# A change to a kernel

A Trainium2 kernel in Tile. Each change is traced through the code before it is run; then its result is given, and at the end why.

## The inputs

From the reference program:

~~~python
kernel_name = 'mk_sandwich_d2_jaxref_r4_e142e5'
~~~

The reference program's inputs, by name, type and shape:

~~~text
L0_attn_x: float32 [4, 1024, 256]
L0_attn_Wq: float32 [256, 256]
L0_attn_Wk: float32 [256, 256]
L0_attn_Wv: float32 [256, 256]
L0_attn_proj: float32 [256, 64]
L0_ffn_gate_w: float32 [8, 256]
L0_ffn_w_gate: float32 [8, 256, 352]
L0_ffn_w_up: float32 [8, 256, 352]
L0_ffn_w_down: float32 [8, 352, 256]
L0_ffn_sw_gate: float32 [256, 704]
L0_ffn_sw_up: float32 [256, 704]
L0_ffn_sw_down: float32 [704, 256]
L1_attn_Wq: float32 [256, 1024]
L1_attn_Wk: float32 [256, 1024]
L1_attn_Wv: float32 [256, 1024]
L1_attn_Wo: float32 [1024, 256]
L1_ffn_ln1_g: float32 [256]
L1_ffn_ln1_b: float32 [256]
L1_ffn_Wqkv: float32 [256, 768]
L1_ffn_Wproj: float32 [256, 256]
L1_ffn_ln2_g: float32 [256]
L1_ffn_ln2_b: float32 [256]
L1_ffn_Wgate: float32 [256, 8]
L1_ffn_W1: float32 [8, 256, 1024]
L1_ffn_b1: float32 [8, 1024]
L1_ffn_W2: float32 [8, 1024, 256]
L1_ffn_b2: float32 [8, 256]
~~~

## The kernel

This version passes the check below. Parts that the changes do not touch are left out, as marked.

~~~python
import math
from contextlib import ExitStack
import concourse.bass as bass
import concourse.tile as tile
from concourse import mybir
# ... lines 6 to 11 stand in the diff
AX = mybir.AxisListType
PSUM = bass.MemoryType.PSUM
DRAM = bass.MemoryType.DRAM
P = 128
D = 256
NC = D // P
B = 4
L = 1024
TPB = L // P
NT = B * TPB
EPS = 1e-5
PF = 64
E = 8
# ... lines 25 to 28 left out
H4, HD4 = 16, 16
F4 = 1024
CAP = 1024
SLOTS = E * CAP
ROWS = SLOTS + P
MASK = -(2.0**100)
def chunks(width):
    return [(i, min(P, width - i * P)) for i in range((width + P - 1) // P)]
class Ctx:
    def __init__(self, ctx, tc):
        self.tc, self.nc = tc, tc.nc
# ... lines 40 to 62 stand in the diff
        if self.turn:
            self.nc.vector.tensor_copy(out, in_)
        else:
            self.nc.scalar.copy(out, in_)
    def stats(self, rows, kept=""):
        nc, n = self.nc, len(rows)
        st = self.small.tile([P, TPB, 6], F32, tag="st", name="st")
        mv = self.small.tile([P, TPB, 2], F32, tag="mv" + kept, name="mv")
        ve = self.small.tile([P, TPB], F32, tag="ve", name="ve")
        rstd = self.small.tile([P, TPB], F32, tag="rstd" + kept, name="rstd")
        for j, row in enumerate(rows):
            nc.vector.bn_stats(st[:, j, :], row)
            nc.vector.bn_aggr(mv[:, j, :], st[:, j, :])
        nc.vector.tensor_scalar(ve[:, :n], mv[:, :n, 1], EPS, None, ALU.add)
        nc.gpsimd.tensor_tensor(rstd[:, :n], ve[:, :n], self.mhalf[:, :n], ALU.pow)
        return mv, rstd
    def normalise(self, out, in_, st, j):
        mv, rstd = st
        self.nc.vector.tensor_scalar(
            out, in_, mv[:, j, 0:1], rstd[:, j : j + 1], ALU.subtract, ALU.mult
        )
    def add_normalised(self, x, rows, pool):
        st = self.stats(rows)
        for j, row in enumerate(rows):
            t = pool.tile([P, D], F32, tag="lnout", name="lnout", bufs=3)
            self.normalise(t, row, st, j)
            self.nc.gpsimd.tensor_tensor(x[j], x[j], t, ALU.add)
    def transposed(self, out, rows, affine=None):
        nc = self.nc
        for c in range(NC):
            for j in range(0, len(rows), 4):
                n = min(4, len(rows) - j)
                ps = self.tr("ps_t")
                for k in range(n):
                    nc.tensor.transpose(
                        ps[:, k * P : (k + 1) * P],
                        rows[j + k][:, c * P : (c + 1) * P],
                        self.ident,
                    )
                to = out[:, c, j * P : (j + n) * P]
                if affine is None:
                    self.copy(to, ps[:, : n * P])
                else:
                    g, b = affine
                    nc.vector.tensor_scalar(
# ... lines 108 to 125 stand in the diff
        nc.vector.tensor_reduce(m, lg, AX.X, ALU.max)
        nc.vector.tensor_tensor(lg, lg, self.wide(m), ALU.subtract)
        sc = small.tile([P, TPB, E], F32, tag="sc", name="sc")
        nc.scalar.activation(sc, lg, AF.Exp)
        s = small.tile([P, TPB], F32, tag="lgs", name="lgs")
        nc.vector.tensor_reduce(s, sc, AX.X, ALU.add)
        nc.vector.reciprocal(s, s)
        nc.vector.tensor_tensor(sc, sc, self.wide(s), ALU.mult)
        return sc
    @staticmethod
    def wide(a):
        return a.unsqueeze(2).to_broadcast([P, TPB, E])
    def top(self, sc):
        nc, small = self.nc, self.small
        m = small.tile([P, TPB], F32, tag="topm", name="topm")
        nc.vector.tensor_reduce(m, sc, AX.X, ALU.max)
        eq = small.tile([P, TPB, E], F32, tag="topeq", name="topeq")
        nc.vector.tensor_tensor(eq, sc, self.wide(m), ALU.is_equal)
        nc.vector.tensor_tensor(eq, eq, self.rev, ALU.mult)
        r = small.tile([P, TPB], F32, tag="topr", name="topr")
        nc.vector.tensor_reduce(r, eq, AX.X, ALU.max)
        oh = small.tile([P, TPB, E], F32, tag="oh", name="oh", bufs=6)
        nc.vector.tensor_tensor(oh, self.rev, self.wide(r), ALU.is_equal)
        return oh
    def top2(self, sc):
        first = self.top(sc)
        rest = self.small.tile([P, TPB, E], F32, tag="rest", name="rest")
        self.nc.vector.scalar_tensor_tensor(rest, first, -2.0, sc, ALU.mult, ALU.add)
        return first, self.top(rest)
    def causal_heads(self, pool, i, heads, step, out, after=None):
        nc = self.nc
        n, G = (i + 1) * P, len(heads)
        live = {}
        def scores():
            ps = self.big("ps_s")
            for g, (qT, kT, _) in enumerate(heads):
                for c in range(0, n, 512):
                    w = min(512, n - c)
                    to = ps[:, g * step + c : g * step + c + w]
                    nc.tensor.matmul(to, qT, kT[:, c : c + w], start=True, stop=True)
            s3 = ps[:, : G * step].rearrange("p (g s) -> p g s", g=G)
            last = s3[:, :, n - P : n]
            nc.vector.tensor_tensor(
                last, last, self.mask.unsqueeze(1).to_broadcast([P, G, P]), ALU.add
            )
            nm = self.small.tile([P, 4], F32, tag="nm", name="nm", bufs=4)
            nc.vector.tensor_reduce(nm[:, :G], s3[:, :, :n], AX.X, ALU.max, negate=True)
            e = live["e"] = pool.tile([P, L], F32, tag="e", name="e", bufs=3)
            for g in range(G):
                nc.scalar.activation(
                    e[:, g * n : (g + 1) * n], s3[:, g, :n], AF.Exp, bias=nm[:, g : g + 1]
                )
        def turn():
            e = live.pop("e")
            eT = live["eT"] = pool.tile([P, L], F32, tag="eT", name="eT", bufs=2)
            for c in range(0, G * n, 512):
                w = min(512, G * n - c)
                pt = self.tr("ps_eT")
                for j in range(0, w, P):
                    nc.tensor.transpose(pt[:, j : j + P], e[:, c + j : c + j + P], self.ident)
                self.copy(eT[:, c : c + w], pt[:, :w])
        def values():
            eT = live.pop("eT")
            for g, (_, _, v) in enumerate(heads):
                for t in range(i + 1):
                    at = (g * (i + 1) + t) * P
                    nc.tensor.matmul(
                        out(g), eT[:, at : at + P], v(t), start=(t == 0), stop=(t == i)
                    )
        self.pipe.push(scores, turn, values, after)
class Pipe:
    def __init__(self):
        self.ahead, self.after = [], []
    def push(self, scores, turn, values, after):
        first = self.ahead.pop(0) if len(self.ahead) == 2 else None
# ... lines 201 to 206 left out
    def end(self, group):
        _, values, after = group
# ... lines 209 to 215 left out
    def flush(self):
        for group in self.ahead:
            group[0]()
            self.end(group)
        self.ahead = []
        self.settle()
# ... lines 222 to 225 left out
class LinearAttention:
# ... lines 227 to 248 left out
    def features(self, out, ps, n):
        nc = self.k.nc
        rows = out.shape[0]
# ... lines 252 to 255 left out
    def batch(self, x, b):
        k, nc, pool = self.k, self.k.nc, self.pool
        mq, mk = self.m
        rows = [x[:, b * TPB + j, :] for j in range(TPB)]
        st = k.stats(rows)
# ... lines 261 to 263 left out
        xT = pool.tile([P, NC, L], F32, tag="xT", name="xT", bufs=2)
        k.transposed(xT, [xn[:, j, :] for j in range(TPB)])
        qT = pool.tile([PF, L], F32, tag="qf", name="qf", bufs=1)
        ps = k.big("ps_q")
# ... lines 268 to 275 left out
        ps = k.acc("ps_k")
# ... lines 277 to 284 left out
        ps = k.acc("ps_kx")
# ... lines 286 to 296 left out
        ps = k.acc("ps_kv")
# ... lines 298 to 304 left out
        for j in range(TPB):
# ... lines 306 to 312 left out
            nc.scalar.activation(y[:, j, :], ps[:, :D], AF.Copy, scale=z)
        k.add_normalised(rows, [y[:, j, :] for j in range(TPB)], pool)
class SwigluMoe:
    GROUP = 4
    def __init__(self, k, pool, gateT, w_gate, w_up, w_down, sw_gate, sw_up, sw_down):
        nc = k.nc
        self.k, self.pool = k, pool
        self.gate = per_chunk(nc, pool, gateT, "gateT")
# ... lines 321 to 326 left out
        parts += [(w_gate[e], w_up[e], w_down[e]) for e in range(E)]
        full = F2 // P
        for e, (wg, wu, wd) in enumerate(parts):
            g = per_chunk(nc, pool, wg, f"w_gate{e}")
            u = per_chunk(nc, pool, wu, f"w_up{e}")
            d = pool.tile([P, len(chunks(F2)), D], F32, name=f"w_down{e}")
# ... lines 333 to 336 left out
            self.experts.append((g, u, d))
    def batch(self, x, b):
        k, nc, pool = self.k, self.k.nc, self.pool
        rows = [x[:, b * TPB + j, :] for j in range(TPB)]
        st = k.stats(rows)
        xn = pool.tile([P, TPB, D], F32, tag="xn", name="xn2", bufs=2)
        for j in range(TPB):
# ... lines 344 to 352 stand in the diff
        nc.vector.tensor_reduce(s, comb, AX.X, ALU.add)
        nc.vector.tensor_scalar(s, s, 1e-20, None, ALU.add)
        nc.vector.reciprocal(s, s)
        nc.vector.tensor_tensor(comb, comb, k.wide(s), ALU.mult)
        nc.vector.tensor_scalar(comb, comb, ROUTE_SCALE, None, ALU.mult)
        G, W = self.GROUP, self.GROUP * P
        for g0 in range(0, TPB, G):
            cols = slice(g0 * P, g0 * P + W)
            y = pool.tile([P, G, D], F32, tag="y2", name="y2", bufs=2)
            parts = chunks(F2)
            for e, (wg, wu, wd) in enumerate(self.experts):
                hT = pool.tile([P, len(parts), W], F32, tag="hT", name="hT", bufs=2)
                for f, n in parts:
                    ps = k.big("ps_gu")
                    for half, w in ((0, wg), (1, wu)):
                        for c in range(NC):
                            nc.tensor.matmul(
                                ps[:n, half * 512 : half * 512 + W],
                                w[:, c, f * P : f * P + n],
                                xT[:, c, cols],
                                start=(c == 0), stop=(c == NC - 1),
# ... lines 374 to 376 left out
                    nc.vector.tensor_tensor(hT[:n, f, :], sg[:n], ps[:n, 512 : 512 + W], ALU.mult)
                for t0 in range(0, G, 2):
                    ps = k.acc("ps_y")
                    for t in (t0, t0 + 1):
                        to = ps[:, (t - t0) * D : (t - t0 + 1) * D]
# ... lines 382 to 401 left out
class CausalAttention:
    NP = H3 // 2
# ... lines 404 to 412 left out
    def run(self, x):
        todo = [(b, hp) for b in range(B) for hp in range(self.NP)]
        self.start(x, 0)
        ready = self.project(0)
        for n, (b, hp) in enumerate(todo):
            qT, kT, v = ready
            for i in range(TPB):
                if i == TPB // 2 and n + 1 < len(todo):
                    if todo[n + 1][1] == 0:
                        self.start(x, b + 1)
                    ready = self.project(todo[n + 1][1])
                self.tile(x, b, hp, i, qT, kT, v)
        self.k.pipe.flush()
    def start(self, x, b):
        k, pool = self.k, self.pool
        rows = [x[:, b * TPB + j, :] for j in range(TPB)]
        st = k.stats(rows)
        xn = pool.tile([P, TPB, D], F32, tag="xn", name="xn3", bufs=2)
        for j in range(TPB):
            k.normalise(xn[:, j, :], rows[j], st, j)
        self.xT = pool.tile([P, NC, L], F32, tag="xT", name="xT3", bufs=2)
        k.transposed(self.xT, [xn[:, j, :] for j in range(TPB)])
        self.xn[b] = xn
    def project(self, hp):
        k, nc, pool, xT = self.k, self.k.nc, self.pool, self.xT
# ... lines 438 to 455 left out
        ps = k.big("ps_v")
# ... lines 457 to 469 left out
    def tile(self, x, b, hp, i, qT, kT, v):
        k, nc, pool = self.k, self.k.nc, self.pool
        live = {}
        def out(a):
            if "o" not in live:
                po = k.acc("ps_o")
                live["o"] = po[:, : 2 * (HD3 + 1)].rearrange("p (a d) -> p a d", a=2)
            return live["o"][:, a, :]
        def after():
            o3 = live.pop("o")
            r = k.small.tile([P, 2], F32, tag="r3", name="r3")
            nc.vector.reciprocal(r, o3[:, :, HD3])
            o = pool.tile([P, 2, HD3], F32, tag="o", name="o", bufs=2)
            nc.vector.tensor_tensor(
                o, o3[:, :, :HD3], r.unsqueeze(2).to_broadcast([P, 2, HD3]), ALU.mult
            )
            pt = k.tr("ps_oT")
            nc.tensor.transpose(pt[:, :P], o.rearrange("p a d -> p (a d)"), k.ident)
            if hp == 0 and i == 0:
                self.oT = pool.tile([P, self.NP, L], F32, tag="oT", name="oT", bufs=1)
            k.copy(self.oT[:, hp, i * P : (i + 1) * P], pt[:, :P])
            if hp == self.NP - 1 and i == TPB - 1:
                self.finish(x, b)
        heads = [
            (
                qT[a * HD3 : (a + 1) * HD3, i * P : (i + 1) * P],
                kT[a * HD3 : (a + 1) * HD3, :],
                lambda t, a=a: v[:, t, a, :],
            )
            for a in range(2)
        ]
        if i < 4:
            k.causal_heads(pool, i, heads, 512, out, after)
        else:
            k.causal_heads(pool, i, heads[:1], (i + 1) * P, out)
            k.causal_heads(pool, i, heads[1:], (i + 1) * P, lambda g: out(1), after)
    def finish(self, x, b):
        k, nc = self.k, self.k.nc
        xn = self.xn.pop(b)
        for j in range(TPB):
            ps = k.tr("ps_wo")
            for hp in range(self.NP):
                nc.tensor.matmul(
                    ps[:, :D], self.oT[:, hp, j * P : (j + 1) * P], self.wo[:, hp, :],
                    start=(hp == 0), stop=(hp == self.NP - 1),
                )
            nc.vector.tensor_tensor(xn[:, j, :], ps[:, :D], xn[:, j, :], ALU.add)
        rows = [x[:, b * TPB + j, :] for j in range(TPB)]
        k.add_normalised(rows, [xn[:, j, :] for j in range(TPB)], self.pool)
class RopeBlock:
# ... lines 520 to 525 stand in the diff
        self.keep = keep
        self.affine1 = self.pair_of(w["ln1_g"], w["ln1_b"], "ln1")
        self.affine2 = self.pair_of(w["ln2_g"], w["ln2_b"], "ln2")
        self.wgate = per_chunk(nc, keep, w["Wgate"], "wgate")
        self.xa = keep.tile([P, NT, D], F32, name="xa")
        self.dest = keep.tile([P, NT, 2], I32, name="dest")
        self.gates = keep.tile([P, NT, 2], F32, name="gates")
        dram = ctx.enter_context(tc.tile_pool(name="slots", bufs=1, space=DRAM))
# ... lines 534 to 547 stand in the diff
        self.sin = pool.tile([P, TPB, 4, HD4 // 2], F32, name="sin")
        nc.sync.dma_start(self.cos, w["cos"])
        nc.sync.dma_start(self.sin, w["sin"])
        self.upto = pool.tile([P, P], F32, name="upto")
        make_upper_triangular(nc, self.upto, 1.0, diag=True)
        self.ones = pool.tile([P, P], F32, name="ones")
        nc.gpsimd.memset(self.ones, 1.0)
        first = pool.tile([P, TPB, E], I32, name="first_i")
        nc.gpsimd.iota(first, pattern=[[0, TPB], [CAP, E]], base=-1, channel_multiplier=0)
        self.first = pool.tile([P, TPB, E], F32, name="first_f")
        nc.vector.tensor_copy(self.first, first)
        none = pool.tile([P, 1], I32, name="none_i")
        nc.gpsimd.iota(none, pattern=[[0, 1]], base=SLOTS, channel_multiplier=1)
        self.none = pool.tile([P, 1], F32, name="none_f")
# ... lines 562 to 572 stand in the diff
            t = self.keep.tile([P, NC], F32, name=f"{name}_{s}")
            with self.k.nc.allow_non_contiguous_dma(reason="a vector over partitions"):
                self.k.nc.sync.dma_start(t, src.rearrange("(c p) -> p c", p=P))
            out.append(t)
# ... lines 577 to 603 stand in the diff
            ALU.mult,
        )
        qk = qkv[:, :, : 2 * HD4].rearrange("p h (a s d) -> p h a s d", a=2, s=2)
        sin = self.sin[:, n].rearrange("p (a s) d -> p a s d", a=2)
        for s in range(2):
            nc.gpsimd.tensor_tensor(
                tb[:, :, :, s, :], qk[:, :, :, 1 - s, :],
# ... lines 611 to 724 stand in the diff
                before[:, j, :], ps[:, w + (j - 1) * E : w + j * E], before[:, j - 1, :], ALU.add
            )
        self.seen = pool.tile([P, E], F32, tag="seen", name="seen", bufs=2)
# ... lines 728 to 739 stand in the diff
            out = small.tile([P, TPB], F32, tag=name, name=name)
            nc.vector.tensor_tensor(t, values, oh, ALU.mult)
            nc.vector.tensor_reduce(out, t, AX.X, ALU.add)
            return out
        for i, oh in enumerate((first, second)):
            at = slice(b * TPB, (b + 1) * TPB)
            c = pick(count, oh, "pc")
            s = pick(slot, oh, "ps")
            g = pick(sc, oh, "pg")
            nc.vector.tensor_scalar(c, c, float(CAP), None, ALU.is_le)
            nc.vector.tensor_tensor(self.gates[:, at, i], g, c, ALU.mult)
            nc.vector.tensor_scalar(s, s, self.none, None, ALU.subtract)
            nc.vector.tensor_tensor(s, s, c, ALU.mult)
            nc.vector.tensor_scalar(self.dest[:, at, i], s, self.none, None, ALU.add)
        for j in range(TPB):
            for i in range(2):
                nc.gpsimd.indirect_dma_start(
                    out=self.slots_in,
# ... lines 758 to 760 left out
                    in_=t2[:, j, :],
                    in_offset=None,
                )
def gelu_experts(k, block, w, out, x):
# ... lines 765 to 768 left out
    with ExitStack() as ctx:
# ... lines 770 to 778 left out
        for e in range(E):
# ... lines 780 to 788 left out
            xT = pool.tile([P, NC, CAP], F32, tag="xT", name="xT4", bufs=2)
            k.transposed(xT, [xin[:, s, :] for s in range(nslot)], block.affine2)
            hT = pool.tile([P, nf, CAP], F32, tag="hT", name="hTe", bufs=1)
# ... lines 792 to 802 left out
            for s in range(nslot):
# ... lines 804 to 809 left out
                nc.vector.tensor_tensor(y[:, s, :], ps[:, :D], b2[:, e, :], ALU.add)
            nc.scalar.dma_start(
                block.slots_out[e * CAP : (e + 1) * CAP, :].rearrange("(s p) d -> p s d", p=P), y
            )
        G = 4
        for n0 in range(0, NT, G):
            rows = []
            for n in range(n0, n0 + G):
                row = block.xa[:, n, :]
                for i in range(2):
                    t = pool.tile([P, D], F32, tag="got", name="got", bufs=6)
                    nc.gpsimd.indirect_dma_start(
                        out=t,
                        out_offset=None,
                        in_=block.slots_out,
                        in_offset=bass.IndirectOffsetOnAxis(ap=block.dest[:, n, i : i + 1], axis=0),
                    )
                    nc.vector.scalar_tensor_tensor(
                        row, t, block.gates[:, n, i : i + 1], row, ALU.mult, ALU.add
                    )
                rows.append(row)
            k.add_normalised([x[:, n, :] for n in range(n0, n0 + G)], rows, pool)
            nc.sync.dma_start(out[:, n0 : n0 + G, :], x[:, n0 : n0 + G, :])
@with_exitstack
def sandwich(ctx, tc, w, out):
    nc = tc.nc
    k = Ctx(ctx, tc)
    x = k.const.tile([P, NT, D], F32, name="x")
    src = w["x"].rearrange("b (n p) d -> p (b n) d", p=P)
# ... lines 839 to 845 stand in the diff
            w["sw_gate"], w["sw_up"], w["sw_down"],
        )
        lin.batch(x, 0)
        for b in range(B):
# ... lines 850 to 863 stand in the diff
    inv = f(1.0) / np.power(f(10000.0), np.arange(0, HD4, 2, dtype=f) / f(HD4))
    ang = np.arange(L, dtype=f)[:, None] * inv
    sin, cos = np.sin(ang), np.cos(ang)
    s = f(1.0 / math.sqrt(HD4))
    tables = (
# ... lines 869 to 871 left out
    return [
        np.ascontiguousarray(t.reshape(TPB, P, 4, HD4 // 2).transpose(1, 0, 2, 3)) for t in tables
# ... lines 874 to 923 left out
~~~

## The check

Each version is built for the chip and then run in the instruction-level simulator with its race detector on. The run must end, and the outputs must be finite and agree with the reference within bounds. A version can fail by a data race, a semaphore race, a deadlock, NaN or inf, wrong values, a read of memory that it has not written, or a refusal by the build. The simulator fills memory that was never written with NaN and refuses most reads of bytes that still belong to an earlier tile. Tile gives a tile its slot at its first write; tiles of one tag take their slots in the order in which the code first writes them, while other ready work may be reordered; a deadlock over slots is found when the kernel is built. The race detector takes semaphore waits and drains, with what follows from them, as order. Queue order serves between TensorE's matmuls and transposes, except in the row-tile case below; on another engine it does not order a compute instruction's write after an earlier compute instruction's read, whatever the distance. It also counts as data races, when nothing orders them, two engines on one PSUM bank and 32-partition quadrant, reads included; two matmuls from different row tiles of one tiling mode into one bank and quadrant; and two Pool instructions in which different Q7 cores both read or both write the same 16 partitions, the cores being counted from each operand's start partition. A wait on an engine's compute instruction covers its earlier compute instructions. Most reads of SBUF or PSUM bytes last written under another tensor's name are refused, padding included.

## Change 1, to the kernel above

~~~diff
--- before.py
+++ after.py
@@ -6,6 +6,7 @@
 from concourse._compat import with_exitstack
 from concourse.masks import make_causal_mask, make_identity, make_upper_triangular
 F32 = mybir.dt.float32
+BF16 = mybir.dt.bfloat16
 I32 = mybir.dt.int32
 AF = mybir.ActivationFunctionType
 ALU = mybir.AluOpType
@@ -40,23 +41,35 @@
         nc = tc.nc
         self.const = ctx.enter_context(tc.tile_pool(name="const", bufs=1))
         self.small = ctx.enter_context(tc.tile_pool(name="small", bufs=3))
-        self.psum = ctx.enter_context(tc.tile_pool(name="psum", bufs=2, space=PSUM))
         self.turn = 0
         self.pipe = Pipe()
         self.ident = self.const.tile([P, P], F32, name="ident")
         make_identity(nc, self.ident)
         self.mask = self.const.tile([P, P], F32, name="causal")
         make_causal_mask(nc, self.mask, MASK)
+        self.ident16 = self.const.tile([P, P], BF16, name="ident16")
+        nc.vector.tensor_copy(self.ident16, self.ident)
+        self.mask16 = self.const.tile([P, P], BF16, name="causal16")
+        nc.vector.tensor_copy(self.mask16, self.mask)
         self.mhalf = self.const.tile([P, TPB], F32, name="mhalf")
         nc.gpsimd.memset(self.mhalf, -0.5)
         self.rev = self.const.tile([P, TPB, E], F32, name="rev")
         for e in range(E):
             nc.gpsimd.memset(self.rev[:, :, e : e + 1], float(E - e))
+    def open_psum(self, ctx, name, banks=False):
+        self.banks = banks
+        self.psum = ctx.enter_context(self.tc.tile_pool(name=name, bufs=2, space=PSUM))
     def big(self, name):
         return self.psum.tile([P, 1024], F32, tag="big", name=name)
+    def bank(self, name):
+        return self.psum.tile([P, 512], F32, tag="bank", name=name, bufs=8)
     def tr(self, name):
+        if self.banks:
+            return self.bank(name)
         return self.psum.tile([P, 512], F32, tag="tr", name=name)
     def acc(self, name):
+        if self.banks:
+            return self.bank(name)
         return self.psum.tile([P, 512], F32, tag="acc", name=name)
     def copy(self, out, in_):
         self.turn ^= 1
@@ -108,18 +121,18 @@
                         to, ps[:, : n * P], g[:, c : c + 1], b[:, c : c + 1],
                         ALU.mult, ALU.add,
                     )
-    def router(self, xT, gate):
-        nc, small = self.nc, self.small
-        ps = self.tr("ps_logits")
-        for j in range(TPB):
+    def logits(self, ps, xT, gate, first, n):
+        for j in range(n):
             for c in range(NC):
-                nc.tensor.matmul(
-                    ps[:, j * E : (j + 1) * E],
+                self.nc.tensor.matmul(
+                    ps[:, (first + j) * E : (first + j + 1) * E],
                     xT[:, c, j * P : (j + 1) * P],
                     gate[:, c, :],
                     start=(c == 0),
                     stop=(c == NC - 1),
                 )
+    def router(self, ps):
+        nc, small = self.nc, self.small
         lg = small.tile([P, TPB, E], F32, tag="lg", name="lg")
         nc.vector.tensor_copy(lg.rearrange("p a e -> p (a e)"), ps[:, : TPB * E])
         m = small.tile([P, TPB], F32, tag="lgm", name="lgm")
@@ -344,9 +357,11 @@
             k.normalise(xn[:, j, :], rows[j], st, j)
         xT = pool.tile([P, NC, L], F32, tag="xT", name="xT2", bufs=2)
         k.transposed(xT, [xn[:, j, :] for j in range(TPB)])
-        sc = k.router(xT, self.gate)
+        ps = k.tr("ps_logits")
+        k.logits(ps, xT, self.gate, 0, TPB)
+        sc = k.router(ps)
         first, second = k.top2(sc)
-        comb = k.small.tile([P, TPB, E], F32, tag="comb", name="comb")
+        comb = k.small.tile([P, TPB, E], F32, tag="comb", name="comb", bufs=2)
         nc.vector.tensor_tensor(comb, first, second, ALU.add)
         nc.vector.tensor_tensor(comb, comb, sc, ALU.mult)
         s = k.small.tile([P, TPB], F32, tag="combs", name="combs")
@@ -520,6 +535,7 @@
     SLOT = 32
     PER = P // SLOT
     NG = H4 // PER
+    VW = HD4 + 1
     def __init__(self, k, ctx, keep, w):
         nc, tc = k.nc, k.tc
         self.k = k
@@ -534,14 +550,6 @@
         self.slots_in = dram.tile([ROWS, D], F32, name="slots_in")
         self.slots_out = dram.tile([ROWS, D], F32, name="slots_out")
         pool = self.pool = ctx.enter_context(tc.tile_pool(name="rope", bufs=1))
-        zero = pool.tile([P, D], F32, name="zero")
-        nc.gpsimd.memset(zero, 0.0)
-        flat = self.slots_in.rearrange("(p r) d -> p r d", p=P)
-        for j in range(0, ROWS // P, 13):
-            nc.sync.dma_start(
-                flat[:, j : j + 13, :], zero.unsqueeze(1).to_broadcast([P, 13, D])
-            )
-        nc.sync.dma_start(self.slots_out[SLOTS:, :], zero)
         self.wqkv = per_chunk(nc, pool, w["Wqkv"], "wqkv")
         self.wproj = per_chunk(nc, pool, w["Wproj"], "wproj")
         self.cos = pool.tile([P, TPB, 4, HD4 // 2], F32, name="cos")
@@ -562,11 +570,27 @@
         nc.vector.tensor_copy(self.none, none)
         self.seen = pool.tile([P, E], F32, name="seen0")
         nc.vector.memset(self.seen, 0.0)
-        self.pads = []
+        self.qpads, self.kpads = [], []
+        for pads, n, what in ((self.qpads, 3, "q"), (self.kpads, 2, "k")):
+            for j in range(n):
+                pad = pool.tile([P, H4, self.SLOT], F32, name=f"{what}pad{j}")
+                nc.gpsimd.memset(pad, 0.0)
+                pads.append(pad)
+        zero = self.qpads[-1].rearrange("p h d -> p (h d)")[:, :D]
+        flat = self.slots_in.rearrange("(p r) d -> p r d", p=P)
+        for j in range(0, ROWS // P, 13):
+            nc.sync.dma_start(
+                flat[:, j : j + 13, :], zero.unsqueeze(1).to_broadcast([P, 13, D])
+            )
+        nc.sync.dma_start(self.slots_out[SLOTS:, :], zero)
+        for pad in self.kpads:
+            nc.gpsimd.memset(pad[:, :, HD4 : HD4 + 1], 1.0)
+        self.values = []
         for j in range(2):
-            pad = pool.tile([P, 2, H4, self.SLOT], F32, name=f"pad{j}")
-            nc.gpsimd.memset(pad, 0.0)
-            self.pads.append(pad)
+            v = pool.tile([P, TPB, H4 * self.VW + self.SLOT - self.VW], F32, name=f"v4_{j}")
+            nc.gpsimd.memset(v, 1.0)
+            self.values.append(v)
+        self.st, self.kT, self.v, self.qTa = {}, {}, {}, {}
     def pair_of(self, g, b, name):
         out = []
         for src, s in ((g, "g"), (b, "b")):
@@ -577,27 +601,26 @@
         return out
     def qkv(self, n, h, kT, v):
         k, nc, pool = self.k, self.k.nc, self.pool
-        hT = pool.tile([P, NC, P], F32, tag="hT", name="hT4", bufs=2)
+        hT = pool.tile([P, NC, P], F32, tag="hT", name="hT4", bufs=1)
         k.transposed(hT, [h], self.affine1)
-        ps = k.big("ps_qkv")
         half = 3 * D // 2
+        qkv = pool.tile([P, H4, 3 * HD4], F32, tag="qkv", name="qkv", bufs=1)
         for a in range(2):
+            ps = k.bank("ps_qkv")
             for c in range(NC):
                 nc.tensor.matmul(
-                    ps[:, a * 512 : a * 512 + half], hT[:, c, :],
-                    self.wqkv[:, c, a * half : (a + 1) * half],
+                    ps[:, :half], hT[:, c, :], self.wqkv[:, c, a * half : (a + 1) * half],
                     start=(c == 0), stop=(c == NC - 1),
                 )
-        qkv = pool.tile([P, H4, 3 * HD4], F32, tag="qkv", name="qkv", bufs=2)
-        for a in range(2):
             k.copy(
                 qkv[:, a * H4 // 2 : (a + 1) * H4 // 2, :].rearrange("p h d -> p (h d)"),
-                ps[:, a * 512 : a * 512 + half],
-            )
-        nc.gpsimd.tensor_copy(v[:, n, :, :HD4], qkv[:, :, 2 * HD4 :])
+                ps[:, :half],
+            )
+        own = v[:, n, : H4 * self.VW].rearrange("p (h d) -> p h d", h=H4)
+        nc.gpsimd.tensor_copy(own[:, :, :HD4], qkv[:, :, 2 * HD4 :])
         h2 = HD4 // 2
         ta = pool.tile([P, H4, 2 * HD4], F32, tag="ropea", name="ropea", bufs=1)
-        tb = pool.tile([P, H4, 2, 2, h2], F32, tag="ropeb", name="ropeb", bufs=2)
+        tb = pool.tile([P, H4, 2, 2, h2], F32, tag="ropeb", name="ropeb", bufs=1)
         nc.vector.tensor_tensor(
             ta, qkv[:, :, : 2 * HD4],
             self.cos[:, n].rearrange("p a d -> p (a d)").unsqueeze(1).to_broadcast([P, H4, 2 * HD4]),
@@ -611,114 +634,205 @@
                 sin[:, :, s, :].unsqueeze(1).to_broadcast([P, H4, 2, h2]),
                 ALU.mult,
             )
-        pad = self.pads[n % 2]
-        for a in range(2):
+        qpad, kpad = self.qpads[n % 3], self.kpads[n % 2]
+        for a, pad in ((0, qpad), (1, kpad)):
             nc.vector.tensor_tensor(
-                pad[:, a, :, :HD4],
+                pad[:, :, :HD4],
                 ta[:, :, a * HD4 : (a + 1) * HD4],
                 tb[:, :, a].rearrange("p h s d -> p h (s d)"),
                 ALU.add,
             )
         qT = pool.tile([P, self.NG, P], F32, tag="qT4", name="qT4", bufs=2)
-        for a in range(2):
-            pt = k.tr("ps_pad")
-            for g in range(self.NG):
-                nc.tensor.transpose(
-                    pt[:, g * P : (g + 1) * P],
-                    pad[:, a, g * self.PER : (g + 1) * self.PER, :].rearrange("p h d -> p (h d)"),
-                    k.ident,
-                )
-            if a == 0:
-                k.copy(qT.rearrange("p g t -> p (g t)"), pt)
-            else:
-                k.copy(kT[:, :, n * P : (n + 1) * P], pt.rearrange("p (g t) -> p g t", g=self.NG))
-        return qT
+        self.slots_to(qT, qpad)
+        self.slots_to(kT[n // 4][:, :, n % 4 * P : (n % 4 + 1) * P], kpad)
+        return qT, qpad
+    def slots_to(self, out, pad):
+        k, nc = self.k, self.k.nc
+        pt = k.bank("ps_pad")
+        for g in range(self.NG):
+            nc.tensor.transpose(
+                pt[:, g * P : (g + 1) * P],
+                pad[:, g * self.PER : (g + 1) * self.PER, :].rearrange("p h d -> p (h d)"),
+                k.ident,
+            )
+        k.copy(out, pt.rearrange("p (g t) -> p g t", g=self.NG))
     def run(self, x):
-        todo = [(b, i) for b in range(B) for i in range(TPB)]
-        ready = self.start(x, *todo[0])
-        for n, (b, i) in enumerate(todo):
-            qT, kT, v = ready
-            groups = self.groups(i)
-            live = {}
-            for j, heads in enumerate(groups):
-                if j == len(groups) // 2 and n + 1 < len(todo):
-                    ready = self.start(x, *todo[n + 1])
-                self.heads(b, i, heads, qT, kT, v, live, j == len(groups) - 1)
-        self.k.pipe.flush()
-    def groups(self, i):
-        at_once = {0: 4, 1: 4, 2: 2, 3: 2}.get(i, 1)
-        same = [list(range(a, H4, self.PER)) for a in range(self.PER)]
-        return [s[j : j + at_once] for s in same for j in range(0, len(s), at_once)]
-    def start(self, x, b, i):
+        blocks = [(b, h) for b in range(B) for h in range(TPB // 4)]
+        ahead = list(self.ahead(x, *blocks[0]))
+        self.merge(ahead, [])
+        for n, (b, h) in enumerate(blocks):
+            more = self.ahead(x, *blocks[n + 1]) if n + 1 < len(blocks) else []
+            self.merge(self.attend(b, h), list(more))
+    @staticmethod
+    def merge(one, other):
+        one, other = list(one), list(other)
+        done = 0
+        for n, step in enumerate(one):
+            step()
+            upto = len(other) * (n + 1) // len(one)
+            for s in other[done:upto]:
+                s()
+            done = upto
+    def ahead(self, x, b, h):
         k, nc, pool = self.k, self.k.nc, self.pool
-        xa = [self.xa[:, b * TPB + j, :] for j in range(TPB)]
-        if i == 0:
-            rows = [x[:, b * TPB + j, :] for j in range(TPB)]
-            st = k.stats(rows)
-            for j in range(TPB):
-                k.normalise(xa[j], rows[j], st, j)
-            self.st = k.stats(xa, "4")
-            self.kT = pool.tile([P, self.NG, L], F32, tag="kT4", name="kT4", bufs=2)
-            self.v = pool.tile([P, TPB, H4, HD4 + 1], F32, tag="v4", name="v4", bufs=2)
-            nc.gpsimd.memset(self.v[:, :, :, HD4 : HD4 + 1], 1.0)
-        h = pool.tile([P, D], F32, tag="h4", name="h4", bufs=2)
-        k.normalise(h, xa[i], self.st, i)
-        return self.qkv(i, h, self.kT, self.v), self.kT, self.v
-    def heads(self, b, i, heads, qT, kT, v, live, last):
+        if h == 0:
+            def begin():
+                xa = [self.xa[:, b * TPB + j, :] for j in range(TPB)]
+                rows = [x[:, b * TPB + j, :] for j in range(TPB)]
+                st = k.stats(rows)
+                for j in range(TPB):
+                    k.normalise(xa[j], rows[j], st, j)
+                self.st[b] = k.stats(xa, "4")
+                self.kT[b] = {}
+                self.v[b] = self.values[b % 2]
+            yield begin
+        def open_half():
+            self.kT[b][h] = pool.tile([P, self.NG, 512], F32, tag="kT4", name="kT4", bufs=3)
+            self.qTa[b, h] = pool.tile([P, self.NG, 512], F32, tag="qTa", name="qTa", bufs=2)
+        yield open_half
+        for i in range(4 * h, 4 * h + 4):
+            own = {}
+            def make(i=i, own=own):
+                row = pool.tile([P, D], F32, tag="h4", name="h4", bufs=1)
+                k.normalise(row, self.xa[:, b * TPB + i, :], self.st[b], i)
+                own["q"] = self.qkv(i, row, self.kT[b], self.v[b])
+            yield make
+            nms = []
+            for c in range(0, (i + 1) * P, 512):
+                w = min(512, (i + 1) * P - c)
+                per = 512 // w
+                last = c + w == (i + 1) * P
+                for g0 in range(0, self.NG, per):
+                    def maxima(i=i, own=own, nms=nms, c=c, w=w, per=per, last=last, g0=g0):
+                        qT, kT = own["q"][0], self.kT[b][c // 512]
+                        if g0 == 0:
+                            nms.append(k.small.tile([P, H4], F32, tag="nm", name="nm", bufs=4))
+                        nm = nms[-1].rearrange("p (g r) -> p g r", r=self.PER)
+                        banks = [k.bank("ps_s") for _ in range(self.PER)]
+                        for u in range(per):
+                            for r, ps in enumerate(banks):
+                                at = slice(r * self.SLOT, r * self.SLOT + HD4)
+                                nc.tensor.matmul(
+                                    ps[:, u * w : (u + 1) * w], qT[at, g0 + u, :],
+                                    kT[at, g0 + u, :w],
+                                    start=(u == 0), stop=(u == per - 1 and not last),
+                                )
+                        for r, ps in enumerate(banks):
+                            s3 = ps[:, : per * w].rearrange("p (u s) -> p u s", u=per)
+                            if last:
+                                nc.tensor.matmul(
+                                    s3[:, :, w - P : w], k.ident16,
+                                    k.mask16.unsqueeze(1).to_broadcast([P, per, P]),
+                                    start=False, stop=True,
+                                )
+                            nc.vector.tensor_reduce(
+                                nm[:, g0 : g0 + per, r], s3, AX.X, ALU.max, negate=True
+                            )
+                    yield maxima
+            def augment(i=i, own=own, nms=nms):
+                qpad = own["q"][1]
+                if len(nms) == 1:
+                    nc.vector.tensor_copy(qpad[:, :, HD4], nms[0])
+                else:
+                    nc.vector.tensor_tensor(qpad[:, :, HD4], nms[0], nms[1], ALU.min)
+                self.slots_to(self.qTa[b, h][:, :, i % 4 * P : (i % 4 + 1) * P], qpad)
+            yield augment
+    def attend(self, b, h):
         k, nc, pool = self.k, self.k.nc, self.pool
-        n = (i + 1) * P
-        def out(g):
-            if "o" not in live:
-                po = k.acc("ps_o4")
-                live["o"] = po[:, : H4 * (HD4 + 1)].rearrange("p (h d) -> p h d", h=H4)
-            return live["o"][:, heads[g], :]
-        def after():
-            o3 = live.pop("o")
-            r = k.small.tile([P, H4], F32, tag="r4", name="r4")
-            nc.vector.reciprocal(r, o3[:, :, HD4])
-            o = pool.tile([P, H4, HD4], F32, tag="o4", name="o4", bufs=2)
-            nc.vector.tensor_tensor(
-                o, o3[:, :, :HD4], r.unsqueeze(2).to_broadcast([P, H4, HD4]), ALU.mult
-            )
-            oT = pool.tile([P, NC, P], F32, tag="oT4", name="oT4", bufs=2)
-            k.transposed(oT, [o.rearrange("p h d -> p (h d)")])
-            pp = k.tr("ps_proj")
-            for c in range(NC):
-                nc.tensor.matmul(
-                    pp[:, :D], oT[:, c, :], self.wproj[:, c, :],
-                    start=(c == 0), stop=(c == NC - 1),
-                )
-            xa = self.xa[:, b * TPB + i, :]
-            nc.vector.tensor_tensor(xa, pp[:, :D], xa, ALU.add)
-            if i == TPB - 1:
-                self.route(b, [self.xa[:, b * TPB + j, :] for j in range(TPB)])
-        def operands(hd):
-            g, at = hd // self.PER, hd % self.PER * self.SLOT
-            return (
-                qT[at : at + HD4, g, :], kT[at : at + HD4, g, :], lambda t: v[:, t, hd, :],
-            )
-        step = n if n <= 256 or n > 512 else 512
-        k.causal_heads(
-            pool, i, [operands(hd) for hd in heads], step, out, after if last else None
+        tiles = 4 * h + 4
+        os = []
+        for g in range(self.NG):
+            live, waiting = {}, []
+            def product(t, et, off, g=g, live=live):
+                if t == 0:
+                    live["o"] = k.bank("ps_o4")
+                for r in range(self.PER):
+                    at = r * self.SLOT
+                    v0 = (g * self.PER + r) * self.VW
+                    nc.tensor.matmul(
+                        live["o"][at : at + self.SLOT, off:],
+                        self.v[b][:, t, v0 : v0 + self.SLOT], et[r],
+                        start=(t == 0), stop=(t == tiles - 1),
+                    )
+            for t in range(tiles):
+                def scores(t=t, g=g, product=product, waiting=waiting):
+                    off = max(0, t - 4 * h) * P
+                    kT, qT = self.kT[b][t // 4], self.qTa[b, h]
+                    et = pool.tile([P, self.PER, 512], F32, tag="et", name="et", bufs=2)
+                    for r in range(self.PER):
+                        at = slice(r * self.SLOT, r * self.SLOT + HD4 + 1)
+                        ps = k.bank("ps_sT")
+                        nc.tensor.matmul(
+                            ps[:, : 512 - off], kT[at, g, t % 4 * P : (t % 4 + 1) * P],
+                            qT[at, g, off:], start=True, stop=True,
+                        )
+                        nc.scalar.activation(et[:, r, off:], ps[:, : 512 - off], AF.Exp)
+                    if t >= 4 * h:
+                        own = et[:, :, off : off + P]
+                        nc.gpsimd.affine_select(
+                            out=own, in_=own, compare_op=ALU.is_ge, fill=0.0, base=0,
+                            pattern=[[0, self.PER], [1, P]], channel_multiplier=-1,
+                        )
+                    waiting.append((t, [et[:, r, off:] for r in range(self.PER)], off))
+                    if len(waiting) == 2:
+                        product(*waiting.pop(0))
+                yield scores
+            def close(live=live, product=product, waiting=waiting):
+                while waiting:
+                    product(*waiting.pop(0))
+                o = pool.tile([P, 512], F32, tag="os", name="os", bufs=4)
+                k.copy(o, live.pop("o"))
+                os.append(o)
+            yield close
+        for j in range(4):
+            def finish(j=j):
+                self.finish(b, 4 * h + j, [o[:, j * P : (j + 1) * P] for o in os])
+            yield finish
+        if h == TPB // 4 - 1:
+            yield lambda: self.route(b, [self.xa[:, b * TPB + j, :] for j in range(TPB)])
+    def finish(self, b, i, os):
+        k, nc, pool = self.k, self.k.nc, self.pool
+        ps = k.bank("ps_of")
+        for g, o in enumerate(os):
+            nc.tensor.transpose(ps[:, g * P : (g + 1) * P], o, k.ident)
+        o3 = ps.rearrange("p (h d) -> p h d", h=H4)
+        r = k.small.tile([P, H4], F32, tag="r4", name="r4")
+        nc.vector.reciprocal(r, o3[:, :, HD4])
+        o = pool.tile([P, H4, HD4], F32, tag="o4", name="o4", bufs=1)
+        nc.vector.tensor_tensor(
+            o, o3[:, :, :HD4], r.unsqueeze(2).to_broadcast([P, H4, HD4]), ALU.mult
         )
+        oT = pool.tile([P, NC, P], F32, tag="oT4", name="oT4", bufs=1)
+        k.transposed(oT, [o.rearrange("p h d -> p (h d)")])
+        pp = k.tr("ps_proj")
+        for c in range(NC):
+            nc.tensor.matmul(
+                pp[:, :D], oT[:, c, :], self.wproj[:, c, :],
+                start=(c == 0), stop=(c == NC - 1),
+            )
+        xa = self.xa[:, b * TPB + i, :]
+        nc.vector.tensor_tensor(xa, pp[:, :D], xa, ALU.add)
     def route(self, b, xa):
         k, nc, pool, small = self.k, self.k.nc, self.pool, self.k.small
         st = k.stats(xa)
         t2 = pool.tile([P, TPB, D], F32, tag="t2", name="t2", bufs=1)
         for j in range(TPB):
             k.normalise(t2[:, j, :], xa[j], st, j)
-        t2T = pool.tile([P, NC, L], F32, tag="t2T", name="t2T", bufs=1)
-        k.transposed(t2T, [t2[:, j, :] for j in range(TPB)], self.affine2)
-        sc = k.router(t2T, self.wgate)
+        ps = k.bank("ps_logits")
+        for j in range(0, TPB, 4):
+            t2T = pool.tile([P, NC, 512], F32, tag="t2T", name="t2T", bufs=1)
+            k.transposed(t2T, [t2[:, i, :] for i in range(j, j + 4)], self.affine2)
+            k.logits(ps, t2T, self.wgate, j, 4)
+        sc = k.router(ps)
         first, second = k.top2(sc)
-        mask = small.tile([P, TPB, E], F32, tag="mask", name="mask")
+        mask = small.tile([P, TPB, E], F32, tag="mask", name="mask", bufs=2)
         nc.vector.tensor_tensor(mask, first, second, ALU.add)
         m2 = mask.rearrange("p a e -> p (a e)")
         ps = k.tr("ps_count")
         w = TPB * E
         nc.tensor.matmul(ps[:, :w], self.upto, m2, start=True, stop=True)
         nc.tensor.matmul(ps[:, w : 2 * w], self.ones, m2, start=True, stop=True)
-        before = small.tile([P, TPB, E], F32, tag="before", name="before")
+        before = small.tile([P, TPB, E], F32, tag="before", name="before", bufs=2)
         nc.vector.tensor_copy(before[:, 0, :], self.seen)
         for j in range(1, TPB):
             nc.vector.tensor_tensor(
@@ -728,12 +842,12 @@
         nc.vector.tensor_tensor(
             self.seen, ps[:, w + (TPB - 1) * E : w + w], before[:, TPB - 1, :], ALU.add
         )
-        count = small.tile([P, TPB, E], F32, tag="count", name="count")
+        count = small.tile([P, TPB, E], F32, tag="count", name="count", bufs=2)
         nc.vector.tensor_tensor(
             count.rearrange("p a e -> p (a e)"), ps[:, :w],
             before.rearrange("p a e -> p (a e)"), ALU.add,
         )
-        slot = small.tile([P, TPB, E], F32, tag="slot", name="slot")
+        slot = small.tile([P, TPB, E], F32, tag="slot", name="slot", bufs=2)
         nc.vector.tensor_tensor(slot, count, self.first, ALU.add)
         t = small.tile([P, TPB, E], F32, tag="pick", name="pick", bufs=2)
         def pick(values, oh, name):
@@ -839,7 +953,9 @@
     for b in range(B):
         nc.sync.dma_start(x[:, b * TPB : (b + 1) * TPB, :], src[:, b * TPB : (b + 1) * TPB, :])
     out = out.rearrange("b (n p) d -> p (b n) d", p=P)
-    with tc.tile_pool(name="first", bufs=1) as pool:
+    with ExitStack() as stage:
+        k.open_psum(stage, "psum1")
+        pool = stage.enter_context(tc.tile_pool(name="first", bufs=1))
         lin = LinearAttention(k, pool, w["Wq0"], w["Wk0"], w["WvT0"], w["proj"])
         moe = SwigluMoe(
             k, pool, w["gateT"], w["w_gate"], w["w_up"], w["w_down"],
@@ -850,14 +966,19 @@
             if b + 1 < B:
                 lin.batch(x, b + 1)
             moe.batch(x, b)
-    with tc.tile_pool(name="attn", bufs=1) as pool:
+    with ExitStack() as stage:
+        k.open_psum(stage, "psum3")
+        pool = stage.enter_context(tc.tile_pool(name="attn", bufs=1))
         attn = CausalAttention(k, pool, w["Wq1"], w["Wk1"], w["Wv1"], w["Wo1"])
         attn.run(x)
     with tc.tile_pool(name="keep", bufs=1) as keep:
         with ExitStack() as rope:
+            k.open_psum(rope, "psum4", banks=True)
             block = RopeBlock(k, rope, keep, w)
             block.run(x)
-        gelu_experts(k, block, w, out, x)
+        with ExitStack() as stage:
+            k.open_psum(stage, "psum5")
+            gelu_experts(k, block, w, out, x)
 def rope_tables():
     import numpy as np
     f = np.float32
~~~

### Trace

1. Inventory of the hunks.
   - Imports: adds `BF16`.
   - `Ctx`: PSUM pools now come from `open_psum`. It adds `bank` (tag "bank", 8 buffers of 2 KiB), `ident16` and `mask16`.
   - Router: split into `logits(ps, ...)` and `router(ps)`.
   - Small pool: `comb`, `mask`, `before`, `count` and `slot` go to 2 buffers.
   - `RopeBlock.__init__`: three query pads, two key pads (slot column 16 set to 1.0), and two value tiles of width 287. Zeroing of DRAM now reads `qpads[-1]`.
   - `qkv`/`slots_to`: write `qT`, half-length `kT` tiles and the pads.
   - `run`/`merge`/`ahead`/`attend`/`finish`: transposed attention, with row maxima computed first.
   - `route`: transposes in halves.
   - `sandwich`: opens and closes PSUM per stage.

2. PSUM space. With `banks=False`, "big" takes 2 × 4 KiB, and "tr" and "acc" take 2 × 2 KiB each, which makes 16 KiB. With `banks=True`, only "bank" is drawn: 8 × 2 KiB = 16 KiB. Each pool closes with its `ExitStack` before the next opens. Rope uses `bank`, `tr` and `acc` but never `big`. This fits.

3. SBUF in the rope stage is near the limit, so it is added in bytes per partition.
   - const: x 32768, ident and causal 1024, the bf16 pair 512, mhalf 32, rev 256 = 34592.
   - keep: xa 32768, dest and gates 512, wgate 64, affines 128 = 33472.
   - rope: weights 8192, cos/sin 2048, upto/ones 1024, first/none/seen0 608, pads 10240, values 18368, kT4 24576, qTa 16384, h4 and hT4 2048, qkv 3072, ropea/b 4096, qT4 4096, et 16384, os 8192, o4 and oT4 2048, t2 8192, t2T 4096, seen 64 = 133728.
   - small: the printed tags give about 10240.

   The sum is 212032. The Trainium skill's SBUF page gives about 208 KiB usable. Spare is about 800 bytes. Tags in left-out lines could add to small; nothing printed exceeds the limit.

4. `maxima`, i=0: w=128, per=4, `last` true. Four banks are drawn, and row tile r (partitions 32r to 32r+15) writes only bank r. At u=0 `start` clears the whole bank's bits. For u=1..3, `start=False` meets clear bits in fresh columns and overwrites. The mask matmul with `start=False` covers columns already set, so it adds. That agrees with the PSUM page's per-bank clearing.
   - Middle, i=2: w=384, per=1; the mask lands on columns 256..383.
   - Last, i=7: c=0 has w=512 with no mask; c=512 has w=512 with the mask on 384..511.

5. Is the mask matmul a cross-row-tile conflict with the score matmul? Its K is 128, so it uses the full array, while the scores use a 32-row tile. The conflict rule names different row tiles of one tiling mode, and these are two modes. No two 32-row tiles share a bank: a bank passes to another r only after its reader (DVE's reduce, or ScalarE's Exp in `scores`) has released it, and that reader waits on PE's last write. No conflict follows.

6. Mask values: -2^100 is a power of two, exact in bf16, and identity times mask adds finite zeros elsewhere. Both operands are bf16 and the output is fp32 PSUM. Orientation is query on partitions and key on columns, as the earlier vector add used it.

7. `nm`: [P,16], viewed as g, r. Each reduce fills `g0:g0+per` for every r, so all 16 columns are written. For i≥4 two tiles live under 4 buffers, and `min` of negated maxima is the negated overall maximum.

8. `augment` writes slot column 16 of `qpad`, then transposes it to `qTa`. `kpad` column 16 stays 1.0 because the vector writes only `:HD4`. Rows 0..16 of each slot therefore give score minus maximum. The earlier `qT` may carry stale row 16, but `maxima` reads only 16 rows.

9. `scores`: each r has its own bank. For h=0, t=3, off=384: width 128, with `et[:, r, 384:]` written, selected and read. `affine_select` keeps column − partition ≥ 0, meaning query ≥ key. It runs on SBUF, legal for Pool. A masked exponent is replaced by 0, and earlier queries are cut by `off`.

10. `product`: output partitions 32r..32r+31 are four column tiles of one bank, each K=128 in a single row tile. At t=0, off=0, so the start covers all 512 columns; later t accumulate at `off:`. The value slice ends at most at 255+32=287, the tile width. Row 16 of a slot is the ones column; rows 17..31 are finite neighbours or ones, never used. All 128 partitions of `o` are written before the copy, so `finish` transposes written data.

11. Could slots deadlock? `et` has 2 buffers: after scores(1), product(0) runs, then scores(2) takes slot 0; `close` drains before the next g. `kT4` has 3: during attend(b,1), both halves of b and half 0 of b+1 live. Half 1 of b+1 first writes in the next block, after the last reads of b. `qTa` has 2: current and next. `os` has 4, and all `finish` steps precede the next block's copies. Banks: the accumulator, four for maxima, plus one for another transient, at most six of 8. Every wait points backwards in code order.

12. Closures: `i`, `own`, `nms`, `c`, `g0`, `live` and `waiting` are bound by defaults. `list(...)` expands generators without running steps; the steps then run in order, so `own["q"]` exists before `maxima`, and `begin` precedes `open_half`. `merge` empties the other list on its final step, since `upto` reaches its length.

13. Zero source: `qpads[-1]` is memset to 0, the DMAs read its first 256 of 512 columns, and its first compute write comes at i=2. Tile tracks that write against the reads. 65 rows in steps of 13 are covered exactly. `own` writes 16 of 17 columns per head, keeping the ones; `values[b % 2]` for b+1 is the tile that b−1 has finished with.

14. `route`: `ps_logits` takes columns 0..31, then 32..63. Later starts clear bits, not data, and finished columns are not added to again. `t2T` with one buffer waits for its PE readers. `xa` of tile i is normalised in the block ahead of its `finish`, so no projected row is read as input.

15. Forecast: no printed line leads to a failure. The riskiest new access is the bank shared by row-tiled scores and the mask matmul, which are in two tiling modes; `banks = [k.bank("ps_s") for _ in range(self.PER)]` gives one bank per row tile. The remaining doubt is the roughly 800 bytes of SBUF against tags in unseen lines. A pass is expected.

Verdict before the run: it passes the check (chance of passing: 79 in 100).

### Result

The version passed the check. It also gave the right result on a Trainium2 chip.

## Why change 1 passed

A near version read memory that it had not written, or went out of bounds:

~~~text
RuntimeError: Attempt to read data for psum tensor ps_o4_19218 (id: 2311) accessed memory that's potentially conflicting with
  - ps_sT_19189 (line 65, id: 2303)
~~~

From that version to this one (the hunks that bear on the fault; 4 others are left out):

~~~diff
--- before.py
+++ after.py
@@ -536,4 +536,5 @@
     PER = P // SLOT
     NG = H4 // PER
+    VW = HD4 + 1
     def __init__(self, k, ctx, keep, w):
         nc, tc = k.nc, k.tc
@@ -587,6 +588,6 @@
         self.values = []
         for j in range(2):
-            v = pool.tile([P, TPB, H4, HD4 + 1], F32, name=f"v4_{j}")
-            nc.gpsimd.memset(v[:, :, :, HD4 : HD4 + 1], 1.0)
+            v = pool.tile([P, TPB, H4 * self.VW + self.SLOT - self.VW], F32, name=f"v4_{j}")
+            nc.gpsimd.memset(v, 1.0)
             self.values.append(v)
         self.st, self.kT, self.v, self.qTa = {}, {}, {}, {}
@@ -616,5 +617,6 @@
                 ps[:, :half],
             )
-        nc.gpsimd.tensor_copy(v[:, n, :, :HD4], qkv[:, :, 2 * HD4 :])
+        own = v[:, n, : H4 * self.VW].rearrange("p (h d) -> p h d", h=H4)
+        nc.gpsimd.tensor_copy(own[:, :, :HD4], qkv[:, :, 2 * HD4 :])
         h2 = HD4 // 2
         ta = pool.tile([P, H4, 2 * HD4], F32, tag="ropea", name="ropea", bufs=1)
@@ -747,7 +749,8 @@
                 for r in range(self.PER):
                     at = r * self.SLOT
+                    v0 = (g * self.PER + r) * self.VW
                     nc.tensor.matmul(
-                        live["o"][at : at + HD4 + 1, off:],
-                        self.v[b][:, t, g * self.PER + r, :], et[r],
+                        live["o"][at : at + self.SLOT, off:],
+                        self.v[b][:, t, v0 : v0 + self.SLOT], et[r],
                         start=(t == 0), stop=(t == tiles - 1),
                     )
~~~

The place most easily broken is the accumulator bank `ps_o4`. Each head of a group writes one 32-partition slot of it, though a head has only 17 useful rows (16 values and the ones column). `close` then copies the whole [128, 512] bank with `k.copy(o, live.pop("o"))`, and `finish` transposes all 128 partitions of `o`.

The passing code writes every one of those partitions: `live["o"][at : at + self.SLOT, off:]` takes 32 rows, fed by a stationary slice `v0 : v0 + self.SLOT`. For the last head v0 is 255, so the slice ends at 287, the tile's width, and `nc.gpsimd.memset(v, 1.0)` gives the spare columns written, finite bytes.

The near version wrote `live["o"][at : at + HD4 + 1, off:]`, 17 rows, so rows 17 to 31 of each slot still held the bank's earlier tile. Tag "bank" hands its eight slots to scores and accumulators alike, and the message names exactly that: a read of `ps_o4_19218` meeting bytes of `ps_sT_19189`. That the read is the copy in `close` is likely; the message does not name the instruction. The deciding rule, that most reads of bytes that still belong to an earlier tile are refused, comes from the stated check and the message.

The trace in hindsight. The forecast was right. Step 10 decided it: it names 32 output rows per slot, the width 287, and "All 128 partitions of `o` are written before the copy". Step 15 instead names the score banks as the riskiest access, which the near version's run does not bear out.

Step 2 is false in "Rope uses `bank`, `tr` and `acc`": no printed line of `RopeBlock` calls `acc` after the change. With `banks=True` it would draw from tag "bank" anyway, so the space count stands.

Step 14's "`xa` of tile i is normalised in the block ahead of its `finish`" holds for the `k.normalise(row, ...)` in `make`, on which its conclusion rests; `begin` fills all eight tiles of a batch earlier, two blocks ahead for half 1.

Step 3's small-pool figure recounts to 10240 from the printed tags; the result settles that SBUF fits, whatever the left-out lines add. Step 5's reading of tiling modes is settled for the checker by the pass.

To carry over. When small heads are packed into 32-partition slots of one PSUM bank that is later copied whole, check that the matmuls write every partition of each slot, padding rows included, and that their stationary slice stays inside written bytes.
